# A change to a kernel

A Trainium2 kernel in raw Bass. Each change is traced through the code before it is run; then its result is given, and at the end why.

## The inputs

From the reference program:

~~~python
kernel_name = 'mk_vit_tower_d1_tok_img768_r4_cad461'
~~~

The reference program's inputs, by name, type and shape:

~~~text
x: float32 [64, 3, 96, 96]
L0_tok_ln1_g: float32 [768]
L0_tok_ln1_b: float32 [768]
L0_tok_W_lin: float32 [768, 192]
L0_tok_b_lin: float32 [192]
L0_tok_ln2_g: float32 [192]
L0_tok_ln2_b: float32 [192]
L0_tok_pos_embedding: float32 [1, 37, 192]
L0_tok_cls_token: float32 [1, 1, 192]
L0_attn_Wq: float32 [192, 512]
L0_attn_Wk: float32 [192, 512]
L0_attn_Wv: float32 [192, 768]
L0_attn_Wrk: float32 [32, 512]
L0_attn_r_w_bias: float32 [8, 64]
L0_attn_r_r_bias: float32 [8, 64]
L0_attn_Wo: float32 [768, 192]
L0_attn_bo: float32 [192]
L0_ffn_Wg: float32 [192, 8]
L0_ffn_W1: float32 [8, 192, 768]
L0_ffn_b1: float32 [8, 768]
L0_ffn_W2: float32 [8, 768, 192]
L0_ffn_b2: float32 [8, 192]
~~~

## The kernel

This version passes the check below. Parts that the changes do not touch are left out, as marked.

~~~python
from contextlib import ExitStack
import numpy as np
import concourse.bass as bass
# ... lines 4 to 9 stand in the diff
AX = mybir.AxisListType
B, C, IMG, PATCH = 64, 3, 96, 16
NH = IMG // PATCH
D = 192
T = NH * NH + 1
H, K, V, F = 8, 64, 96, 32
R = 2 * T - 1
E, HID = 8, 4 * D
CAP = int(1.25 * B * T * 2 / E)
EPS = 1e-5
IPG = 3
G = IPG * T
NG = -(-B // IPG)
STEPS = NG // 2
ROWS = NG * G
LAST = B * T - (NG - 1) * G
G2 = 2 * G
KD = D // 2
HB = H // 2
WIDE = 640
SKEW = WIDE - 1
REL_IMG = T * SKEW
SPLIT = 96
PD = C * PATCH * PATCH
PC = PD // 128
XF = NH * PD
ZR = 8
TAIL = 4
XW = D + TAIL
# ... lines 39 to 44 stand in the diff
RT = 8
RANKED = [0, 1, 2, 7, 3, 8, 4, 9, 5, 10, 6]
SLOTS_AFTER = {2: 0, 4: 1, 6: 2, 8: 3, 9: 4, 10: 5, 11: 6, 12: 7, 13: 8}
HALF_ULP = 2.0 ** -25
BIG = 1.0e6
assert NG % 2 == 0 and 36 * WIDE + H * R <= REL_IMG
def head_at(j):
    return j % HB * 2 + j // HB
def is_step(s, n):
    return isinstance(s, int) and s == n
def tile_rows(i):
    return min(128, CAP - 128 * i)
def build(nc, x, ln1_g, ln1_b, W_lin, b_lin, ln2_g, ln2_b, pos_embedding, cls_token,
          Wq, Wk, Wv, Wrk, r_w_bias, r_r_bias, Wo, bo, Wg, W1, b1, W2, b2,
          c_ident, c_block, c_ind, c_pos, c_iota, c_upper, c_real, c_tok, c_blank, out):
    h_dram = nc.dram_tensor("h_tokens", [ROWS, D], F32).ap()
    rel_dram = nc.dram_tensor("rel_scores", [NG * IPG * REL_IMG + WIDE], F32).ap()
    xbuf = nc.dram_tensor("routed_rows", [E * CAP, XW], F32).ap()
    ybuf = nc.dram_tensor("expert_out", [2 * ROWS, D], F32).ap()
# ... lines 64 to 103 stand in the diff
                words = n if dt is F32 else n // 2
                a, at[0] = at[0], at[0] + words
                assert at[0] <= memory.shape[1]
# ... lines 107 to 113 stand in the diff
        qw = piece(128, HB * G2).rearrange("p (m n) -> p m n", m=HB)
        qr = piece(128, HB * G2).rearrange("p (m n) -> p m n", m=HB)
        kT = piece(128, HB * G2).rearrange("p (m n) -> p m n", m=HB)
        v_sb = piece(G, 2 * H * V).rearrange("p (g n) -> p g n", g=2)
        rel = piece(G, 2 * H * R).rearrange("p (g n) -> p g n", g=2)
        relw = piece(G, 2 * H * T).rearrange("p (g n) -> p g n", g=2)
        sc = piece(G, 2 * H * T).rearrange("p (g n) -> p g n", g=2)
        pb = piece(G, 2 * H * G).rearrange("p (g n) -> p g n", g=2)
        pT = piece(G, 2 * H * G).rearrange("p (g n) -> p g n", g=2)
# ... lines 123 to 136 stand in the diff
        posB = piece(128, NH * NH // 2 * D).rearrange("p (j n) -> p j n", j=NH // 2)
# ... lines 138 to 213 stand in the diff
        s_aw = sem("attn_weights_loaded")
        s_set = sem("memsets_done")
        s_setv = sem("dve_consts_done")
        s_gw = sem("gw_done")
        s_mean = sem("colmean_psum")
        s_rkp = sem("rk_psum")
        s_wc = sem("w_centred")
# ... lines 221 to 235 left out
        s_wb = sem("weighted_bias_ready")
# ... lines 237 to 279 left out
        s_bef = sem("before_ready")
        s_cnt = sem("before_counted")
        s_nudge = sem("nudged_prios_ready")
        s_sgn = sem("signs_ready")
        s_own = sem("own_tiles_ready")
        s_pba = sem("prio_rows_ready_act")
        s_xe0 = sem("expert_rows_cleared")
# ... lines 287 to 301 stand in the diff
        s_out = [sem(f"out_stored{p}") for p in range(2)]
        def bc(ap, shape):
# ... lines 304 to 309 stand in the diff
            def load_x(j):
                for f in range(2):
                    for u in range(2):
                        sp.dma_start(wide[64 * u:64 * u + 64, j * XF + f * (XF // 2):j * XF + (f + 1) * (XF // 2)],
                                     x[2 * j + u][:, f * (XF // 2):(f + 1) * (XF // 2)]).then_inc(s_x[j][f], 16)
            sp.dma_start(W_raw[:, :, :], W_lin.rearrange("(c p) d -> p c d", p=128)).then_inc(s_early, 16)
            sp.dma_start(g1[:, :], ln1_g).then_inc(s_early, 16)
            sp.dma_start(bb1[:, :], ln1_b).then_inc(s_early, 16)
            row = lambda ap: ap.rearrange("(a d) -> a d", a=1)
            sp.dma_start(blin[:, :], row(b_lin)).then_inc(s_early, 16)
            sp.dma_start(ident[:, :], c_ident).then_inc(s_early, 16)
            load_x(0)
            load_x(1)
            sp.dma_start(block[:, :], c_block).then_inc(s_const, 16)
            sp.dma_start(ind[:, :], c_ind).then_inc(s_const, 16)
            sp.dma_start(pos_f[:, :], c_pos).then_inc(s_const, 16)
            sp.dma_start(iota8[:, :, :], c_iota[0:G]).then_inc(s_const, 16)
            sp.dma_start(eidx[:, :], c_iota[:, 0, :]).then_inc(s_const, 16)
            sp.dma_start(upper[:, :], c_upper).then_inc(s_const, 16)
            sp.dma_start(real[:, :], c_real).then_inc(s_const, 16)
            sp.dma_start(blank[:, :], c_blank).then_inc(s_const, 16)
            sp.dma_start(g2B[:, :], bc(row(ln2_g), [128, D])).then_inc(s_const, 16)
            sp.dma_start(b2B[:, :], bc(row(ln2_b), [128, D])).then_inc(s_const, 16)
            for n in range(NH):
                src = pos_embedding[0, 1 + n * NH:1 + (n + 1) * NH, :].rearrange("(a t) d -> a (t d)", a=1)
                sp.dma_start(posB[64 * (n % 2):64 * (n % 2) + 64, n // 2, :],
                             bc(src, [64, NH * D])).then_inc(s_const, 16)
            sp.dma_start(clsB[:, 0, :], bc(cls_token[0], [64, D])).then_inc(s_const, 16)
            sp.dma_start(clsB[:, 1, :], bc(pos_embedding[0, 0:1, :], [64, D])).then_inc(s_const, 16)
            load_x(2)
            sp.dma_start(wq[:, :, :], Wq.rearrange("(k p) n -> p k n", k=2)).then_inc(s_aw, 16)
            sp.dma_start(wk[:, :, :], Wk.rearrange("(k p) n -> p k n", k=2)).then_inc(s_aw, 16)
            sp.dma_start(wv[:, :, :], Wv.rearrange("(k p) n -> p k n", k=2)).then_inc(s_aw, 16)
            sp.dma_start(wrk[:, :], Wrk).then_inc(s_aw, 16)
            sp.dma_start(rwb[:, :], r_w_bias).then_inc(s_aw, 16)
            sp.dma_start(rrb[:, :], r_r_bias).then_inc(s_aw, 16)
            sp.dma_start(wo[:, :, :], Wo.rearrange("(c p) d -> p c d", p=128)).then_inc(s_aw, 16)
            sp.dma_start(boB[:, :], bc(row(bo), [G, D])).then_inc(s_aw, 16)
            sp.dma_start(wg[:, :, :], Wg.rearrange("(k p) n -> p k n", k=2)).then_inc(s_aw, 16)
            sp.dma_start(tok[:, :], c_tok).then_inc(s_aw, 16)
# ... lines 350 to 352 left out
            sp.dma_start(xbuf[0:n0].rearrange("(p n) w -> p n w", p=128),
                         bc(blank[:, :].rearrange("p (a w) -> p a w", a=1), [128, n0 // 128, XW])).then_inc(s_fill, 16)
            sp.dma_start(xbuf[n0:E * CAP], blank[0:E * CAP - n0, :]).then_inc(s_fill, 16)
            nz = 2 * ROWS // ZR
            for a in range(0, nz, 128):
                n = min(128, nz - a)
                sp.dma_start(ybuf[a * ZR:(a + n) * ZR].rearrange("(n r) d -> n (r d)", r=ZR),
                             zeros[0:n, :]).then_inc(s_fill, 16)
            if 2 * ROWS % ZR:
                sp.dma_start(ybuf[nz * ZR:2 * ROWS], zeros[0:2 * ROWS % ZR, 0:D]).then_inc(s_fill, 16)
            hv = h_dram[0:B * T, :].rearrange("(b t) d -> b t d", t=T)
            for j in range(NH // 2):
# ... lines 365 to 369 left out
                if j == 0:
                    sp.wait_ge(s_cls, 1)
                    sp.dma_start(hv[:, 0, :], clsP[:, :]).then_inc(s_ho[0], 16)
                    sp.dma_start(h_dram[B * T:ROWS, :], zeros[0:ROWS - B * T, 0:D]).then_inc(s_ho[0], 16)
# ... lines 374 to 376 left out
            for a, b_ in ((0, 2), (2, NG)):
                sp.dma_start(h_all[0:SPLIT, a:b_], hg[0:SPLIT, a:b_]).then_inc(s_h, 16)
                sp.dma_start(h_all[SPLIT:G, a:b_], hg[SPLIT:G, a:b_]).then_inc(s_h, 16)
# ... lines 380 to 382 left out
            def rel_roundtrip(s):
                for g in range(2):
                    base = (2 * s + g) * (IPG * REL_IMG)
# ... lines 386 to 390 left out
                for g in range(2):
                    base = (2 * s + g) * (IPG * REL_IMG) + T - 1
                    sp.wait_ge(s_ro[g], 16 * 6 * (s + 1))
                    if not isinstance(s, int) or s:
                        sp.wait_ge(s_sc[g], s)
                    for p0, p1 in ((0, SPLIT), (SPLIT, G)):
                        sp.dma_start(relw[p0:p1, g, :].rearrange("p (h t) -> p h t", h=H),
                                     rows_of(base + p0 * SKEW, p1 - p0, SKEW).rearrange(
                                         "p (h r) -> p h r", h=H)[:, :, 0:T]).then_inc(s_ri[g], 16)
# ... lines 400 to 410 stand in the diff
                             xbuf[bass.ds(e * CAP, full * 128)].rearrange("(n q) w -> q n w", q=128)
# ... lines 412 to 429 stand in the diff
            def load_y(s, p):
                for k in range(2):
                    for p0, p1 in ((0, SPLIT), (SPLIT, G)):
                        sp.dma_start(ycat[p0:p1, p, k], yv[p0:p1, k, bass.ds(2 * s, 2), :]).then_inc(s_yl[p], 16)
            def store(s, p, groups):
                for g, n in groups:
                    for p0, p1 in ((0, min(n, SPLIT)), (SPLIT, n)):
                        if p1 > p0:
                            sp.dma_start(out[bass.ds((2 * s + g) * G + p0, p1 - p0)],
                                         res[p0:p1, p, g]).then_inc(s_out[p], 16)
# ... lines 440 to 456 left out
        def _(pe):
# ... lines 458 to 464 left out
            pe.matmul(PS[:, 7, 0:D], ones[0:1, :], blin[:, :], start=False, stop=True).then_inc(s_mean, 1)
# ... lines 466 to 639 left out
            for nth, j in enumerate(2 * q + a for q in RANKED for a in range(2)):
                at = PS[0:G, 6 + nth // 2 % 2, j % 2 * E:(j % 2 + 1) * E]
                if j < NG - RT:
                    pe.wait_ge(s_bef, j + 1)
                if nth == 0:
                    pe.wait_ge(s_own, 1)
                if nth % 2 == 0 and nth >= 4:
                    pe.wait_ge(s_slot, nth // 2 - 1)
                if j == NG - RT:
                    pe.wait_ge(s_sgn, 1)
                for i in range(NG):
                    if i == j or j < NG - RT:
                        lhsT = own[:, j, :] if i == j else before[j % 2][:, i, :]
                        last = pe.matmul(at, lhsT, ohb[:, i, :],
                                         start=(j % 2 == 0 and i == 0), stop=True, skip_group_check=True)
                    else:
                        last = pe.matmul(at, sgn[:, j - (NG - RT), i, :], ohh[:, i, :],
                                         start=(j % 2 == 0 and i == 0), stop=True, skip_group_check=True)
                if j >= NG - RT:
# ... lines 659 to 705 stand in the diff
                act.wait_ge(s_tT, u + 1)
                if u >= 2:
                    act.wait_ge(s_tz, u - 1)
                nc.scalar.copy(xTt[:, u % 2, :, :].rearrange("p (a c) n -> p a (c n)", a=2),
                               PS[:, 2 * (u % 2):2 * (u % 2) + 2, 0:384]).then_inc(s_tTa, 1)
            def rows_transposed(s):
                act.wait_ge(s_xTp, s + 1)
                nc.scalar.copy(xT[:, :, :].rearrange("p k n -> p (k n)"), PS[0:KD, 0, 0:2 * G2]).then_inc(s_xT, 1)
            def front(s, first):
                for m2 in range(2):
                    act.wait_ge(s_qp, s * 2 + m2 + 1)
# ... lines 717 to 721 left out
                for g in range(2):
# ... lines 723 to 725 left out
                    nc.scalar.copy(rel[:, g, :].rearrange("p (a n) -> p a n", a=2),
                                   PS[0:G, (6, 0)[g]:(8, 2)[g], 0:HB * R]).then_inc(s_re[g], 1)
# ... lines 728 to 732 left out
            def values(s):
                for g in range(2):
                    act.wait_ge(s_vp[g], s + 1)
                    nc.scalar.copy(v_sb[:, g, :].rearrange("p (a n) -> p a n", a=2),
                                   PS[0:G, 2 * g:2 * g + 2, 0:HB * V]).then_inc(s_v[g], 1)
# ... lines 738 to 744 left out
            def gate(s):
                act.wait_ge(s_xrp, s + 1)
                nc.scalar.copy(xnT[:, :, :].rearrange("p k n -> p (k n)"), PS[0:KD, 2, 0:2 * G2]).then_inc(s_xrT, 1)
# ... lines 748 to 766 left out
            nc.scalar.activation(ex[:, :], ex[:, :], ACT.Exp).then_inc(s_e, 1)
            for b_ in range(3, -(-NG // 4)):
                act.wait_ge(s_pbp, b_ + 1)
                n = min(4, NG - 4 * b_) * G
                last = nc.scalar.copy(prow[:, b_ * 4 * G:b_ * 4 * G + n], PS[0:G, b_, 0:n])
            last.then_inc(s_pba, 1)
            act.wait_ge(s_pba, 1)
            act.wait_ge(s_nudge, 1)
            pcols = prow[:, (NG - RT) * G:].rearrange("p (j n) -> p j n", j=RT)
            for i in range(NG):
                for j0, j1, bias in ((0, i, prio_dn), (i + 1, NG, prio_up)):
                    a, b_ = max(0, j0 - (NG - RT)), j1 - (NG - RT)
                    if b_ > a:
# ... lines 780 to 799 stand in the diff
            def ch(ins):
                dve.drain()
            v.memset(ones[:, :], 1.0)
            v.memset(zeros[:, :], 0.0).then_inc(s_set, 1)
            v.memset(meanw[:, :], 1.0 / PD).then_inc(s_set, 1)
            v.memset(h_all[:, NG:NG + 2, :], 0.0)
            v.memset(onesb[:, :], 1.0)
            v.memset(nhalf[:, :], -0.5).then_inc(s_setv, 1)
# ... lines 808 to 817 left out
            def ln1_end(j):
# ... lines 819 to 822 left out
                v.tensor_scalar(ve1[:, j, :], mv1[:, j, :, 1], EPS, None, ALU.add).then_inc(s_v1, 1)
# ... lines 824 to 833 left out
            def ln2_stats(j):
# ... lines 835 to 841 left out
                v.tensor_scalar(vet[:, j, :], mvt[:, j, :, 1], EPS, None, ALU.add).then_inc(s_v2, 1)
# ... lines 843 to 848 left out
            for j in range(NH // 2):
                dve.wait_ge(s_r1, j + 1)
                for w in range(NH):
                    u = j * NH + w
                    dve.wait_ge(s_tz, u + 1)
                    v.scalar_tensor_tensor(zt[:, j, w, :], PS[:, 4 + u % 4, 0:D], rs1[:, j, w:w + 1], cB[:, :],
                                           ALU.mult, ALU.add).then_inc(s_tze, 1)
# ... lines 856 to 881 left out
            def softmax(s):
                for g in range(2):
# ... lines 884 to 887 left out
                    for i in range(IPG):
                        ins = v.scalar_tensor_tensor(a3, heads(4 + 2 * g, G)[:, :, i * T:(i + 1) * T],
# ... lines 890 to 956 left out
            src = logit[:, :, :]
            for k, (m, ii) in enumerate(((m1, i1), (m2, i2))):
# ... lines 959 to 963 left out
                if k == 0:
                    ch(v.scalar_tensor_tensor(l2[:, :, :], oh[:, 0], -1.0e30, src, ALU.mult, ALU.add))
                    src = l2[:, :, :]
# ... lines 967 to 974 left out
            v.tensor_scalar(prio[:, :], w01[:, 0, :], -0.75, -0.25, ALU.add, ALU.max).then_inc(s_prio, 1)
            dve.wait_ge(s_prio, 1)
            v.tensor_scalar(prio_up[:, :], prio[:, :], HALF_ULP, None, ALU.add)
            v.tensor_scalar(prio_dn[:, :], prio[:, :], -HALF_ULP, None, ALU.add).then_inc(s_nudge, 1)
# ... lines 979 to 989 left out
            for b_ in range(3):
                dve.wait_ge(s_pbp, b_ + 1)
# ... lines 992 to 994 left out
            def compare(j):
                pj = prow[:, j * G:(j + 1) * G]
                if j >= 2:
                    dve.wait_ge(s_cnt, 2 * RANKED.index(j // 2 - 1) + j % 2 + 1)
# ... lines 999 to 1005 left out
            def compare_own():
# ... lines 1007 to 1010 left out
                v.tensor_tensor(own[:, :, :], nudged[:, :, :], bc(prio[:, :].rearrange("p (j a) -> p j a", a=1), [G, NG, G]),
                                ALU.is_lt).then_inc(s_own, 1)
            def slots(nth):
                dve.wait_ge(s_cnt, 2 * nth + 2)
# ... lines 1015 to 1019 left out
                v.scalar_tensor_tensor(keep[:, :, w2], posk[:, :, w2], float(CAP),
                                          bc(real[:, w2].rearrange("p (a g) -> p a g", a=1), [G, 2, 2]),
                                          ALU.is_lt, ALU.mult)
                ch(v.tensor_tensor(slot[:, :, w2], base[:, :, w2], posk[:, :, w2], ALU.add))
                v.scalar_tensor_tensor(sloti[:, :, w2], keep[:, :, w2], -BIG, slot[:, :, w2], ALU.mult,
                                       ALU.add).then_inc(s_slot, 1)
            compare(0)
            compare_own()
            for j in range(1, NG - RT):
                compare(j)
                if j in SLOTS_AFTER:
# ... lines 1031 to 1061 stand in the diff
                if not isinstance(i, int) or i:
                    dve.wait_ge(s_out[p], i * 64)
                v.tensor_tensor(res[:, p], ycat[:, p, 0], h_all[:, bass.ds(2 * s, 2), :], ALU.add).then_inc(s_sum, 1)
            for p in range(2):
                total(p, p, 0)
            with dve.Fori(1, (STEPS - 1) // 2) as i:
                for p in range(2):
# ... lines 1069 to 1071 left out
        def _(pool):
# ... lines 1073 to 1077 left out
            rsqrt(rs1[:, 0, :], ve1[:, 0, :]).then_inc(s_r1, 1)
            pool.wait_ge(s_const, 16 * N_CONST)
            p_.tensor_tensor(clsP[:, :], clsB[:, 0, :], clsB[:, 1, :], ALU.add).then_inc(s_cls, 1)
            rows = lambda b_: bc(b_[:, :].rearrange("p (a d) -> p a d", a=1), [128, NH, D])
            for j in range(NH // 2):
                pv = posB[:, j, :].rearrange("p (w d) -> p w d", w=NH)
                p_.tensor_tensor(pv, pv, rows(b2B), ALU.add).then_inc(s_pos, 1)
            for j in range(NH // 2):
                if j + 1 < NH // 2:
                    pool.wait_ge(s_v1, j + 2)
                    rsqrt(rs1[:, j + 1, :], ve1[:, j + 1, :]).then_inc(s_r1, 1)
                pool.wait_ge(s_v2, j + 1)
                rsqrt(rst[:, j, :], vet[:, j, :]).then_inc(s_r2, 1)
# ... lines 1091 to 1094 left out
                p_.tensor_tensor(zt[:, j], zt[:, j], posB[:, j, :].rearrange("p (w d) -> p w d", w=NH),
                                 ALU.add).then_inc(s_ht, 1)
            pool.wait_ge(s_aw, 16 * N_AW)
            def ln1(s):
                pool.wait_ge(s_va, s + 1)
                rsqrt(rs[:, :], ve[:, :]).then_inc(s_ra, 1)
            def bias(s):
                pool.wait_ge(s_xn, s + 1)
                hs = h_all[:, bass.ds(2 * s, 2), :]
                p_.tensor_tensor(hs, hs, bc(boB[:, :].rearrange("p (a d) -> p a d", a=1), [G, 2, D]),
                                 ALU.add).then_inc(s_hb, 1)
            def ln2(s):
                for g in range(2):
                    pool.wait_ge(s_vb[g], s + 1)
                    rsqrt(rs2[:, g:g + 1], ve2[:, g:g + 1]).then_inc(s_rb[g], 1)
                for g in range(2):
                    pool.wait_ge(s_xr[g], s + 1)
                    p_.tensor_copy(xr_all[:, 2 * s + g, 0:D], xn2[:, g, :]).then_inc(s_xrc[g], 1)
            ln1(0)
            bias(0)
            ln1(1)
            with pool.Fori(1, STEPS) as s:
                ln2(s - 1)
                bias(s)
                ln1(s + 1)
# ... lines 1120 to 1125 stand in the diff
                if nth % 2 == 0:
                    pool.wait_ge(s_slot, nth // 2 + 1)
                for k in range(2):
                    p_.indirect_dma_start(xbuf, bass.IndirectOffsetOnAxis(ap=sloti[:, k, g:g + 1], axis=0),
# ... lines 1130 to 1136 stand in the diff
                for n in range(NT):
                    last = p_.tensor_scalar(wb2[:, p, n, :], b2s[:, p, :], wsel[:, p, n:n + 1], None, ALU.mult)
                last.then_inc(s_wb, 1)
                pool.wait_ge(s_di, e + 1)
                for n in range(NT):
                    r = tile_rows(n)
                    pool.wait_ge(s_ye, e * NT + n + 1)
                    p_.indirect_dma_start(ybuf, bass.IndirectOffsetOnAxis(ap=dsti[0:r, p, n:n + 1], axis=0),
                                          ye[0:r, p, n, :], None, bounds_check=2 * ROWS - 1,
                                          oob_is_err=False).then_inc(s_ys[p], 16)
# ... lines 1147 to 1152 left out
def constants():
    f = np.float32
    r = np.arange(G)
    block = (r[:, None] // T == r[None, :] // T).astype(f)
    ind = (r[:, None] // T == np.arange(IPG)[None, :]).astype(f)
# ... lines 1158 to 1163 left out
    tok = (np.arange(NG)[None, :] * G + r[:, None]).astype(f)
    blank = np.zeros((128, XW), f)
# ... lines 1166 to 1183 left out
        elif name in ("L0_tok_ln1_g", "L0_tok_ln1_b"):
# ... lines 1185 to 1191 left out
        args.append(nc.dram_tensor(name, a.shape, mybir.dt.from_np(a.dtype), kind="ExternalInput").ap())
# ... lines 1193 to 1196 left out
~~~

## The check

Each version is built for the chip and then run in the instruction-level simulator with its race detector on. The run must end, and the outputs must be finite and agree with the reference within bounds. A version can fail by a data race, a semaphore race, a deadlock, NaN or inf, wrong values, a read of memory that it has not written, or a refusal by the build. The simulator fills memory that was never written with NaN and refuses most reads of bytes that still belong to an earlier tile.

## Change 1, to the kernel above

~~~diff
--- before.py
+++ after.py
@@ -4,6 +4,7 @@
 from concourse import mybir
 F32 = mybir.dt.float32
 BF16 = mybir.dt.bfloat16
+F32R = mybir.dt.float32r
 I32 = mybir.dt.int32
 ALU = mybir.AluOpType
 ACT = mybir.ActivationFunctionType
@@ -39,6 +40,7 @@
 NT = -(-CAP // 128)
 HALF = CAP // 2
 HC = HID // 128
+NARROW_FREE = 3 * HID + HC * D
 N_EARLY, N_CONST, N_AW = 5, 18, 10
 UNITS = NH * NH // 2
 N_FILL = 2 + -(-(2 * ROWS // ZR) // 128) + (2 * ROWS % ZR > 0)
@@ -64,40 +66,53 @@
     with ExitStack() as ctx:
         def sb(name, shape, dt=F32):
             return ctx.enter_context(nc.sbuf_tensor(name, shape, dt))
+        phase = ctx.enter_context(ExitStack())
+        def early(name, shape, dt=F32):
+            return phase.enter_context(nc.sbuf_tensor(name, shape, dt))
         def sem(name):
             return ctx.enter_context(nc.semaphore(name))
         PS = ctx.enter_context(nc.psum_tensor("PS", [128, 8, 512], F32))
         ident = sb("ident", [128, 128])
-        block = sb("block", [G, G])
-        ind = sb("ind", [G, IPG])
-        pos_f = sb("pos_f", [F, R])
-        iota8 = sb("iota8", [G, 2, E])
-        upper = sb("upper", [G, G])
-        real = sb("real", [G, NG])
-        tok = sb("tok", [G, NG])
         eidx = sb("eidx", [128, E])
-        blank = sb("blank", [128, XW])
-        ones = sb("ones", [128, 128])
-        zeros = sb("zeros", [128, ZR * D])
-        meanw = sb("meanw", [128, 128])
-        g1 = sb("g1", [128, PC])
-        bb1 = sb("bb1", [128, PC])
-        blin = sb("blin", [1, D])
-        cB = sb("cB", [128, D])
-        g2B = sb("g2B", [128, D])
-        b2B = sb("b2B", [128, D])
-        clsB = sb("clsB", [64, 2, D])
-        clsP = sb("clsP", [64, D])
-        wq = sb("wq", [KD, 2, H * K])
-        wk = sb("wk", [KD, 2, H * K])
-        wv = sb("wv", [KD, 2, H * V])
-        wrk = sb("wrk", [F, H * K])
-        rk = sb("rk", [128, HB, R])
-        rwb = sb("rwb", [128, HB])
-        rrb = sb("rrb", [128, HB])
-        wo = sb("wo", [128, HC, D])
-        boB = sb("boB", [G, D])
-        wg = sb("wg", [KD, 2, E])
+        h_all = sb("h_all", [G, NG + 2, D])
+        b1s = sb("b1s", [128, 2, HC])
+        b2s = sb("b2s", [128, 2, D])
+        first = sb("first", [128, 2, NT])
+        wsel = sb("wsel", [128, 2, NT])
+        wtmp = sb("wtmp", [128, 2, NT])
+        dst = sb("dst", [128, 2, NT])
+        dsti = sb("dsti", [128, 2, NT], I32)
+        narrow = early("narrow", [128, 60 * D])
+        wide = early("wide", [128, (NH // 2) * XF])
+        block = early("block", [G, G])
+        ind = early("ind", [G, IPG])
+        pos_f = early("pos_f", [F, R])
+        iota8 = early("iota8", [G, 2, E])
+        upper = early("upper", [G, G])
+        real = early("real", [G, NG])
+        tok = early("tok", [G, NG])
+        blank = early("blank", [128, XW])
+        ones = early("ones", [128, 128])
+        zeros = early("zeros", [128, ZR * D])
+        meanw = early("meanw", [128, 128])
+        g1 = early("g1", [128, PC])
+        bb1 = early("bb1", [128, PC])
+        blin = early("blin", [1, D])
+        cB = early("cB", [128, D])
+        g2B = early("g2B", [128, D])
+        b2B = early("b2B", [128, D])
+        clsB = early("clsB", [64, 2, D])
+        clsP = early("clsP", [64, D])
+        wq = early("wq", [KD, 2, H * K])
+        wk = early("wk", [KD, 2, H * K])
+        wv = early("wv", [KD, 2, H * V])
+        wrk = early("wrk", [F, H * K])
+        rk = early("rk", [128, HB, R])
+        rwb = early("rwb", [128, HB])
+        rrb = early("rrb", [128, HB])
+        wo = early("wo", [128, HC, D])
+        boB = early("boB", [G, D])
+        wg = early("wg", [KD, 2, E])
         def carve(memory):
             at = [0]
             def piece(parts, n, dt=F32):
@@ -107,7 +122,6 @@
                 v = memory[0:parts, a:a + words]
                 return v if dt is F32 else v.bitcast(dt)
             return piece
-        wide = sb("wide", [128, (NH // 2) * XF])
         xv = wide[:, :].rearrange("p (j w f) -> p j w f", j=NH // 2, w=NH)
         piece = carve(wide)
         xT = piece(KD, 2 * G2).rearrange("p (k n) -> p k n", k=2)
@@ -123,14 +137,8 @@
         o_sb = piece(G, 2 * H * V).rearrange("p (g n) -> p g n", g=2)
         oT = piece(128, 2 * HC * G).rearrange("p (g n) -> p g n", g=2)
         piece = carve(wide)
-        hT = [piece(128, HC * CAP).rearrange("p (c n) -> p c n", c=HC) for _ in range(2)]
-        piece = carve(wide)
         prow = piece(G, ROWS)
         sgn = piece(G, RT * ROWS, BF16).rearrange("p (j i n) -> p j i n", j=RT, i=NG)
-        piece = carve(wide)
-        ycat = piece(G, 8 * D).rearrange("p (a b c d) -> p a b c d", a=2, b=2, c=2)
-        res = piece(G, 4 * D).rearrange("p (a c d) -> p a c d", a=2, c=2)
-        narrow = sb("narrow", [128, 60 * D])
         piece = carve(narrow)
         W_raw = piece(128, PC * D).rearrange("p (c d) -> p c d", c=PC)
         W_cen = piece(128, PC * D).rearrange("p (c d) -> p c d", c=PC)
@@ -138,76 +146,76 @@
         xTt = piece(128, 2 * 6 * 128).rearrange("p (a c n) -> p a c n", a=2, c=6)
         zt = piece(128, UNITS * D).rearrange("p (j w d) -> p j w d", j=NH // 2, w=NH)
         piece = carve(narrow)
-        xe = piece(128, 2 * NT * XW).rearrange("p (a n w) -> p a n w", a=2, n=NT)
-        xeT_memory = piece(128, 2 * CAP)
-        xeT = xeT_memory[0:KD].rearrange("p (k n) -> p k n", k=2)
-        w1s = piece(KD, 4 * HID).rearrange("p (a k n) -> p a k n", a=2, k=2)
-        w2s = piece(128, 2 * HC * D).rearrange("p (a c d) -> p a c d", a=2, c=HC)
-        ye_memory = piece(128, 2 * NT * D)
-        ye = ye_memory.rearrange("p (a n d) -> p a n d", a=2, n=NT)
-        wb2_memory = sb("wb2", [128, 2 * NT * D])
-        wb2 = wb2_memory[:, :].rearrange("p (a n d) -> p a n d", a=2, n=NT)
-        before = [carve(m)(G, ROWS, BF16).rearrange("p (i n) -> p i n", i=NG) for m in (ye_memory, wb2_memory)]
-        own = carve(xeT_memory)(G, ROWS, BF16).rearrange("p (j n) -> p j n", j=NG)
-        bn1 = sb("bn1", [128, NH // 2, NH, 2, 6])
-        mv1 = sb("mv1", [128, NH // 2, NH, 2])
-        ve1 = sb("ve1", [128, NH // 2, NH])
-        rs1 = sb("rs1", [128, NH // 2, NH])
-        bnt = sb("bnt", [128, NH // 2, NH, 6])
-        mvt = sb("mvt", [128, NH // 2, NH, 2])
-        vet = sb("vet", [128, NH // 2, NH])
-        rst = sb("rst", [128, NH // 2, NH])
-        nhalf = sb("nhalf", [128, NH])
-        h_all = sb("h_all", [G, NG + 2, D])
-        xr_all = sb("xr_all", [G, NG, XW])
-        xn = sb("xn", [G, 2, D])
-        xn2 = sb("xn2", [G, 2, D])
-        xnT = sb("xnT", [KD, 2, G2])
-        st = sb("st", [G, 6])
-        mv = sb("mv", [G, 2, 2])
-        ve = sb("ve", [G, 2])
-        rs = sb("rs", [G, 2])
-        st2 = sb("st2", [G, 6])
-        mv2 = sb("mv2", [G, 2, 2])
-        ve2 = sb("ve2", [G, 2])
-        rs2 = sb("rs2", [G, 2])
-        mx = sb("mx", [G, 2, H])
-        rsum = sb("rsum", [G, 2, H])
-        rinv = sb("rinv", [G, 2, H])
-        logit = sb("logit", [G, NG, E])
-        m1 = sb("m1", [G, NG])
-        m2 = sb("m2", [G, NG])
-        i1 = sb("i1", [G, NG])
-        i2 = sb("i2", [G, NG])
-        oh = sb("oh", [G, 2, NG, E])
-        ohb = sb("ohb", [G, NG, E], BF16)
-        tmp8 = sb("tmp8", [G, NG, E])
-        l2 = sb("l2", [G, NG, E])
-        ex = sb("ex", [G, NG])
-        w01 = sb("w01", [G, 2, NG])
-        prio = sb("prio", [G, NG])
-        prio_up = sb("prio_up", [G, NG])
-        prio_dn = sb("prio_dn", [G, NG])
-        nudged = sb("nudged", [G, NG, G])
-        lower_by = sb("lower_by", [G, G])
-        ohh = sb("ohh", [G, NG, E], BF16)
-        ohn = sb("ohn", [G, NG, E], BF16)
-        ohs = sb("ohs", [G, E])
-        ohsb = sb("ohsb", [G, E], BF16)
-        onesb = sb("onesb", [G, G], BF16)
-        base = sb("base", [G, 2, NG])
-        tmp4 = sb("tmp4", [G, 2, 2, E])
-        posk = sb("posk", [G, 2, NG])
-        keep = sb("keep", [G, 2, NG])
-        slot = sb("slot", [G, 2, NG])
-        sloti = sb("sloti", [G, 2, NG], I32)
-        b1s = sb("b1s", [128, 2, HC])
-        b2s = sb("b2s", [128, 2, D])
-        first = sb("first", [128, 2, NT])
-        wsel = sb("wsel", [128, 2, NT])
-        wtmp = sb("wtmp", [128, 2, NT])
-        dst = sb("dst", [128, 2, NT])
-        dsti = sb("dsti", [128, 2, NT], I32)
+        piece(G, NARROW_FREE)
+        nudged = piece(G, ROWS).rearrange("p (j n) -> p j n", j=NG)
+        own = piece(G, ROWS, BF16).rearrange("p (j n) -> p j n", j=NG)
+        before = [piece(G, ROWS, BF16).rearrange("p (i n) -> p i n", i=NG) for _ in range(2)]
+        bn1 = early("bn1", [128, NH // 2, NH, 2, 6])
+        mv1 = early("mv1", [128, NH // 2, NH, 2])
+        ve1 = early("ve1", [128, NH // 2, NH])
+        rs1 = early("rs1", [128, NH // 2, NH])
+        bnt = early("bnt", [128, NH // 2, NH, 6])
+        mvt = early("mvt", [128, NH // 2, NH, 2])
+        vet = early("vet", [128, NH // 2, NH])
+        rst = early("rst", [128, NH // 2, NH])
+        nhalf = early("nhalf", [128, NH])
+        xr_all = early("xr_all", [G, NG, XW])
+        xn = early("xn", [G, 2, D])
+        xn2 = early("xn2", [G, 2, D])
+        xnT = early("xnT", [KD, 2, G2])
+        st = early("st", [G, 6])
+        mv = early("mv", [G, 2, 2])
+        ve = early("ve", [G, 2])
+        rs = early("rs", [G, 2])
+        st2 = early("st2", [G, 6])
+        mv2 = early("mv2", [G, 2, 2])
+        ve2 = early("ve2", [G, 2])
+        rs2 = early("rs2", [G, 2])
+        mx = early("mx", [G, 2, H])
+        rsum = early("rsum", [G, 2, H])
+        rinv = early("rinv", [G, 2, H])
+        logit = early("logit", [G, NG, E])
+        m1 = early("m1", [G, NG])
+        m2 = early("m2", [G, NG])
+        i1 = early("i1", [G, NG])
+        i2 = early("i2", [G, NG])
+        oh = early("oh", [G, 2, NG, E])
+        ohb = early("ohb", [G, NG, E], BF16)
+        tmp8 = early("tmp8", [G, NG, E])
+        l2 = early("l2", [G, NG, E])
+        ex = early("ex", [G, NG])
+        w01 = early("w01", [G, 2, NG])
+        prio = early("prio", [G, NG])
+        prio_up = early("prio_up", [G, NG])
+        prio_dn = early("prio_dn", [G, NG])
+        lower_by = early("lower_by", [G, G])
+        ohh = early("ohh", [G, NG, E], BF16)
+        ohn = early("ohn", [G, NG, E], BF16)
+        ohs = early("ohs", [G, E])
+        ohsb = early("ohsb", [G, E], BF16)
+        onesb = early("onesb", [G, G], BF16)
+        base = early("base", [G, 2, NG])
+        tmp4 = early("tmp4", [G, 2, 2, E])
+        posk = early("posk", [G, 2, NG])
+        keep = early("keep", [G, 2, NG])
+        slot = early("slot", [G, 2, NG])
+        sloti = early("sloti", [G, 2, NG], I32)
+        phase.close()
+        w1r = sb("w1r", [128, 3, HID])
+        w2r = sb("w2r", [128, HC, D])
+        xe = sb("xe", [128, 2, NT, XW])
+        w1h = sb("w1h", [128, 3, HID], F32R)
+        w1l = sb("w1l", [128, 2, HID], F32R)
+        w2h = sb("w2h", [128, HC, D], F32R)
+        w2l = sb("w2l", [128, HC, D], F32R)
+        xeT = sb("xeT", [128, 3, CAP], F32R)
+        hTh = sb("hTh", [128, HC, CAP], F32R)
+        hTl = sb("hTl", [128, HC, CAP], F32R)
+        hf = sb("hf", [128, 2, CAP])
+        ye = sb("ye", [128, 2, NT, D])
+        wb2 = sb("wb2", [128, 2, NT, D])
+        ycat = sb("ycat", [G, 2, 2, 2, D])
+        res = sb("res", [G, 2, 2, D])
         s_const = sem("const_loaded")
         s_early = sem("tok_weights_loaded")
         s_x = [[sem(f"x_loaded{j}_{f}") for f in range(2)] for j in range(NH // 2)]
@@ -287,15 +295,23 @@
         s_slot = sem("slots_ready")
         s_sct = sem("rows_scattered")
         s_ex = [sem(f"expert_rows_loaded{p}") for p in range(2)]
-        s_ew = [sem(f"expert_weights_loaded{p}") for p in range(2)]
+        s_eb = [sem(f"expert_biases_loaded{p}") for p in range(2)]
+        s_w1r = sem("w1_loaded")
+        s_w2r = sem("w2_loaded")
+        s_w1h = sem("w1_high")
+        s_w1l = sem("w1_low")
+        s_w2h = sem("w2_high")
+        s_w2l = sem("w2_low")
         s_xep = sem("xeT_psum")
-        s_xea = sem("xeT_evac_act")
-        s_xed = sem("xeT_evac_dve")
+        s_xeh = sem("xeT_high")
+        s_xel = sem("xeT_low")
         s_hp = sem("hidden_psum")
         s_hg = sem("hidden_ready")
+        s_hl = sem("hidden_low_ready")
         s_yp = sem("y_psum")
         s_ye = sem("y_scaled")
         s_di = sem("dest_ready")
+        s_zw = sem("w1_low_zeros")
         s_ys = [sem(f"y_scattered{p}") for p in range(2)]
         s_yl = [sem(f"y_loaded{p}") for p in range(2)]
         s_sum = sem("sum_ready")
@@ -304,6 +320,8 @@
             return ap.to_broadcast(shape)
         def heads(bank, n):
             return PS[0:G, bank:bank + 2, :].rearrange("p a (h t) -> p (a h) t", h=HB)[:, :, 0:n]
+        def both_banks(bank):
+            return PS[:, bank:bank + 2, :].rearrange("p a n -> p (a n)")[:, 0:CAP]
         blk = ctx.enter_context(nc.Block())
         @blk.sync
         def _(sp):
@@ -400,11 +418,19 @@
             rel_roundtrip(0)
             with sp.Fori(1, STEPS) as s:
                 rel_roundtrip(s)
-            def load_weights(e, p):
-                sp.dma_start(w1s[:, p], W1[bass.ds(e, 1)].rearrange("a (k p) n -> p (a k) n", k=2)).then_inc(s_ew[p], 16)
-                sp.dma_start(w2s[:, p], W2[bass.ds(e, 1)].rearrange("a (c p) d -> p (a c) d", p=128)).then_inc(s_ew[p], 16)
-                sp.dma_start(b1s[:, p], b1[bass.ds(e, 1)].rearrange("a p c -> p (a c)")).then_inc(s_ew[p], 16)
-                sp.dma_start(b2s[:, p], bc(b2[bass.ds(e, 1)], [128, D])).then_inc(s_ew[p], 16)
+            def load_w1(e):
+                w = W1[bass.ds(e, 1)]
+                half = w.rearrange("a (c p) n -> p (a c) n", p=64)
+                sp.dma_start(w1r[:, 0, :], w.rearrange("a d n -> d (a n)")[0:128]).then_inc(s_w1r, 16)
+                sp.dma_start(w1r[0:64, 1, :], half[:, 0, :]).then_inc(s_w1r, 16)
+                sp.dma_start(w1r[64:128, 1, :], half[:, 2, :]).then_inc(s_w1r, 16)
+                sp.dma_start(w1r[:, 2, :], w.rearrange("a d n -> d (a n)")[64:192]).then_inc(s_w1r, 16)
+            def load_w2(e):
+                sp.dma_start(w2r[:, :, :], W2[bass.ds(e, 1)].rearrange("a (c p) d -> p (a c) d", p=128)
+                             ).then_inc(s_w2r, 16)
+            def load_biases(e, p):
+                sp.dma_start(b1s[:, p], b1[bass.ds(e, 1)].rearrange("a p c -> p (a c)")).then_inc(s_eb[p], 16)
+                sp.dma_start(b2s[:, p], bc(b2[bass.ds(e, 1)], [128, D])).then_inc(s_eb[p], 16)
             def load_rows(e, p):
                 full = CAP // 128
                 sp.dma_start(xe[:, p, 0:full],
@@ -412,18 +438,34 @@
                              ).then_inc(s_ex[p], 16)
                 sp.dma_start(xe[0:CAP - full * 128, p, full],
                              xbuf[bass.ds(e * CAP + full * 128, CAP - full * 128)]).then_inc(s_ex[p], 16)
+            load_w1(0)
+            load_w2(0)
             for p in range(2):
-                load_weights(p, p)
+                load_biases(p, p)
             sp.wait_ge(s_sct, 16 * 2 * NG)
             sp.wait_ge(s_xe0, 1)
             for p in range(2):
                 load_rows(p, p)
-            with sp.Fori(1, E // 2) as i:
-                for p in range(2):
-                    e = i * 2 + p
-                    sp.wait_ge(s_ye, NT * (e - 1))
-                    load_weights(e, p)
-                    load_rows(e, p)
+            def load_next(e, p, more):
+                sp.wait_ge(s_w1h, e)
+                sp.wait_ge(s_w1l, e)
+                load_w1(e)
+                sp.wait_ge(s_w2h, e)
+                sp.wait_ge(s_w2l, e)
+                load_w2(e)
+                if more:
+                    sp.wait_ge(s_di, e)
+                    sp.wait_ge(s_xep, e)
+                    load_rows(e + 1, 1 - p)
+                    sp.wait_ge(s_hg, e * HC)
+                    sp.wait_ge(s_wb, e)
+                    load_biases(e + 1, 1 - p)
+            load_next(1, 1, True)
+            with sp.Fori(1, E // 2 - 1) as i:
+                load_next(i * 2, 0, True)
+                load_next(i * 2 + 1, 1, True)
+            load_next(E - 2, 0, True)
+            load_next(E - 1, 1, False)
             yv = ybuf.rearrange("(k g p) d -> p k g d", k=2, p=G)
             for p in range(2):
                 sp.wait_ge(s_ys[p], 16 * NT * (E // 2))
@@ -659,47 +701,64 @@
                     pe.matmul(at, onesb[:, :], ohsb[:, :], start=False, stop=True, skip_group_check=True)
                     last = pe.matmul(at, onesb[:, :], ohn[:, j, :], start=False, stop=True, skip_group_check=True)
                 last.then_inc(s_cnt, 1)
-            def expert(i2, p, first):
-                e = i2 * 2 + p
+            def expert_rows(e, p, i2):
                 pe.wait_ge(s_ex[p], i2 * 32 + 32)
                 for k in range(2):
                     for i in range(NT):
                         n = tile_rows(i)
-                        last = pe.transpose(PS[0:KD, 2 * k + i // 4, 128 * (i % 4):128 * (i % 4) + n],
-                                            xe[0:n, p, i, k * KD:(k + 1) * KD], ident[0:n, 0:n])
+                        last = pe.transpose(PS[:, 2 * k + i // 4, 128 * (i % 4):128 * (i % 4) + n],
+                                            xe[0:n, p, i, k * 64:k * 64 + 128], ident[0:n, 0:n])
                 last.then_inc(s_xep, 1)
-                pe.wait_ge(s_ew[p], i2 * 64 + 64)
-                pe.wait_ge(s_xea, e + 1)
-                pe.wait_ge(s_xed, e + 1)
-                per = 2 * HC
+            def hidden(e, first):
+                pe.wait_ge(s_xeh, e + 1)
+                pe.wait_ge(s_xel, e + 1)
+                pe.wait_ge(s_w1h, e + 1)
+                pe.wait_ge(s_w1l, e + 1)
+                if first:
+                    pe.wait_ge(s_zw, 1)
+                else:
+                    pe.wait_ge(s_ye, e * NT)
                 for c in range(HC):
+                    if c >= 2:
+                        pe.wait_ge(s_hg, e * HC + c - 1)
+                    w = slice(c * 128, (c + 1) * 128)
                     for n in range(2):
-                        u = 2 * c + n
-                        bank = 4 + u % 4
-                        if u >= 4:
-                            pe.wait_ge(s_hg, e * per + u - 3)
-                        elif u < 2 and not first:
-                            pe.wait_ge(s_ye, e * NT - 1 + u)
-                        for k in range(2):
-                            last = pe.matmul(PS[:, bank, 0:HALF], w1s[:, p, k, c * 128:(c + 1) * 128],
-                                             xeT[:, k, n * HALF:(n + 1) * HALF], start=(k == 0), stop=(k == 1))
-                        last.then_inc(s_hp, 1)
+                        blocks = [(w1h[:, b_, w], b_) for b_ in range(3)] + [(w1l[:, b_, w], b_) for b_ in range(2)]
+                        for nth, (lhsT, b_) in enumerate(blocks):
+                            last = pe.matmul(PS[:, 4 + 2 * (c % 2) + n, 0:HALF], lhsT,
+                                             xeT[:, b_, n * HALF:(n + 1) * HALF],
+                                             start=(nth == 0), stop=(nth == len(blocks) - 1))
+                    last.then_inc(s_hp, 1)
+            def results(e):
+                pe.wait_ge(s_w2h, e + 1)
+                pe.wait_ge(s_w2l, e + 1)
+                pe.wait_ge(s_hg, e * HC + HC)
+                pe.wait_ge(s_hl, e * HC + HC)
                 for i in range(NT):
                     bank = 4 + i % 4
                     n = tile_rows(i)
                     if i >= 4:
                         pe.wait_ge(s_ye, e * NT + i - 3)
-                    else:
-                        pe.wait_ge(s_hg, e * per + per)
                     for c in range(HC):
-                        last = pe.matmul(PS[0:n, bank, 0:D], hT[p][:, c, 128 * i:128 * i + n], w2s[:, p, c, :],
-                                         start=(c == 0), stop=(c == HC - 1))
+                        at = slice(128 * i, 128 * i + n)
+                        pe.matmul(PS[0:n, bank, 0:D], hTh[:, c, at], w2h[:, c, :], start=(c == 0), stop=False)
+                        pe.matmul(PS[0:n, bank, 0:D], hTh[:, c, at], w2l[:, c, :], start=False, stop=False)
+                        last = pe.matmul(PS[0:n, bank, 0:D], hTl[:, c, at], w2h[:, c, :], start=False,
+                                         stop=(c == HC - 1))
                     last.then_inc(s_yp, 1)
-            for p in range(2):
-                expert(0, p, p == 0)
-            with pe.Fori(1, E // 2) as i:
-                for p in range(2):
-                    expert(i, p, False)
+            expert_rows(0, 0, 0)
+            hidden(0, True)
+            expert_rows(1, 1, 0)
+            results(0)
+            with pe.Fori(0, E // 2 - 1) as i:
+                hidden(i * 2 + 1, False)
+                expert_rows(i * 2 + 2, 0, i + 1)
+                results(i * 2 + 1)
+                hidden(i * 2 + 2, False)
+                expert_rows(i * 2 + 3, 1, i + 1)
+                results(i * 2 + 2)
+            hidden(E - 1, False)
+            results(E - 1)
         @blk.scalar
         def _(act):
             for u in range(UNITS):
@@ -780,20 +839,43 @@
                         last = nc.scalar.activation(sgn[:, a:b_, i, :], pcols[:, a:b_, :], ACT.Sign,
                                                     bias=bias[:, i:i + 1], scale=-1.0)
             last.then_inc(s_sgn, 1)
-            def expert(e, p):
+            def w1_high(e):
+                act.wait_ge(s_w1r, e * 64 + 64)
+                act.wait_ge(s_hp, e * HC) if not is_step(e, 0) else None
+                nc.scalar.copy(w1h[:, :, :], w1r[:, :, :]).then_inc(s_w1h, 1)
+            def rows_high(e):
                 act.wait_ge(s_xep, e + 1)
                 for k in range(2):
-                    last = nc.scalar.copy(xeT[:, k, 512:CAP], PS[0:KD, 2 * k + 1, 0:CAP - 512])
-                last.then_inc(s_xea, 1)
+                    last = nc.scalar.copy(xeT[:, k, :], both_banks(2 * k))
+                last.then_inc(s_xeh, 1)
+            def expert(e, p, i2, first):
+                act.wait_ge(s_w2r, e * 16 + 16)
+                if not first:
+                    act.wait_ge(s_yp, e * NT)
+                nc.scalar.copy(w2h[:, :, :], w2r[:, :, :]).then_inc(s_w2h, 1)
+                act.wait_ge(s_eb[p], i2 * 32 + 32)
                 for c in range(HC):
-                    for n in range(2):
-                        act.wait_ge(s_hp, e * (2 * HC) + 2 * c + n + 1)
-                        nc.scalar.activation(hT[p][:, c, n * HALF:(n + 1) * HALF], PS[:, 4 + (2 * c + n) % 4, 0:HALF],
-                                             ACT.Gelu, bias=b1s[:, p, c:c + 1]).then_inc(s_hg, 1)
-            with act.Fori(0, E // 2) as i:
-                for p in range(2):
-                    act.wait_ge(s_ew[p], i * 64 + 64)
-                    expert(i * 2 + p, p)
+                    act.wait_ge(s_hp, e * HC + c + 1)
+                    src = PS[:, 4 + 2 * (c % 2):6 + 2 * (c % 2), 0:HALF]
+                    if not first or c >= 2:
+                        act.wait_ge(s_hl, e * HC + c - 1)
+                    nc.scalar.activation(hf[:, c % 2, :].rearrange("p (a n) -> p a n", a=2), src, ACT.Gelu,
+                                         bias=b1s[:, p, c:c + 1])
+                    nc.scalar.activation(hTh[:, c, :].rearrange("p (a n) -> p a n", a=2), src, ACT.Gelu,
+                                         bias=b1s[:, p, c:c + 1]).then_inc(s_hg, 1)
+            act.wait_ge(s_cnt, NG)
+            w1_high(0)
+            rows_high(0)
+            expert(0, 0, 0, True)
+            rows_high(1)
+            w1_high(1)
+            with act.Fori(0, E // 2 - 1) as i:
+                for p in (1, 0):
+                    e = i * 2 + 2 - p
+                    expert(e, p, i + 1 - p, False)
+                    rows_high(e + 1)
+                    w1_high(e + 1)
+            expert(E - 1, 1, E // 2 - 1, False)
         @blk.vector
         def _(dve):
             v = nc.vector
@@ -1031,31 +1113,61 @@
                     slots(SLOTS_AFTER[j])
             for nth in range(len(SLOTS_AFTER), NG // 2):
                 slots(nth)
-            def expert(e, p, i):
-                dve.wait_ge(s_xep, e + 1)
-                for k in range(2):
-                    last = v.tensor_copy(xeT[:, k, 0:512], PS[0:KD, 2 * k, 0:512])
-                last.then_inc(s_xed, 1)
+            def w1_low(e):
+                dve.wait_ge(s_w1h, e + 1)
+                v.tensor_tensor(w1l[:, 0, :], w1r[:, 0, :], w1h[:, 0, :].bitcast(F32), ALU.subtract)
+                v.tensor_tensor(w1l[64:128, 1, :], w1r[64:128, 2, :], w1h[64:128, 2, :].bitcast(F32),
+                                ALU.subtract).then_inc(s_w1l, 1)
+            def rows_low(e, p):
+                dve.wait_ge(s_xeh, e + 1)
+                v.tensor_tensor(xeT[:, 2, :], both_banks(2), xeT[:, 1, :].bitcast(F32), ALU.subtract)
+                v.tensor_tensor(xeT[0:64, 1, :], both_banks(0)[0:64], xeT[0:64, 0, :].bitcast(F32),
+                                ALU.subtract).then_inc(s_xel, 1)
+            def routing(e, p, i):
                 t = lambda n: xe[:, p, :, D + n]
                 ch(v.tensor_scalar(first[:, p, :], t(2), eidx[:, bass.ds(e, 1)], None, ALU.is_equal))
                 ch(v.tensor_tensor(wtmp[:, p, :], first[:, p, :], t(0), ALU.mult))
                 ch(v.tensor_scalar(first[:, p, :], first[:, p, :], -1.0, 1.0, ALU.mult, ALU.add))
+                v.scalar_tensor_tensor(dst[:, p, :], first[:, p, :], float(ROWS), t(3), ALU.mult, ALU.add)
                 ch(v.tensor_tensor(wsel[:, p, :], first[:, p, :], t(1), ALU.mult))
                 v.tensor_tensor(wsel[:, p, :], wsel[:, p, :], wtmp[:, p, :], ALU.add).then_inc(s_wsel, 1)
-                ch(v.scalar_tensor_tensor(dst[:, p, :], first[:, p, :], float(ROWS), t(3), ALU.mult, ALU.add))
-                dve.wait_ge(s_ys[p], i * (16 * NT)) if not isinstance(i, int) or i else None
+                if not is_step(i, 0):
+                    dve.wait_ge(s_ys[p], i * (16 * NT))
                 v.tensor_copy(dsti[:, p, :], dst[:, p, :]).then_inc(s_di, 1)
+            def hidden_low(e, first):
+                dve.wait_ge(s_w2h, e + 1)
+                v.tensor_tensor(w2l[:, :, :], w2r[:, :, :], w2h[:, :, :].bitcast(F32), ALU.subtract
+                                ).then_inc(s_w2l, 1)
+                for c in range(HC):
+                    dve.wait_ge(s_hg, e * HC + c + 1)
+                    v.tensor_tensor(hTl[:, c, :], hf[:, c % 2, :], hTh[:, c, :].bitcast(F32), ALU.subtract
+                                    ).then_inc(s_hl, 1)
+            def results(e, p):
                 dve.wait_ge(s_wb, e + 1)
                 for n in range(NT):
                     dve.wait_ge(s_yp, e * NT + n + 1)
                     r = tile_rows(n)
                     v.scalar_tensor_tensor(ye[0:r, p, n, :], PS[0:r, 4 + n % 4, 0:D], wsel[0:r, p, n:n + 1],
                                            wb2[0:r, p, n, :], ALU.mult, ALU.add).then_inc(s_ye, 1)
-            for p in range(2):
-                expert(p, p, 0)
-            with dve.Fori(1, E // 2) as i:
-                for p in range(2):
-                    expert(i * 2 + p, p, i)
+            v.memset(w1l[0:64, 1, :].bitcast(F32), 0.0).then_inc(s_zw, 1)
+            w1_low(0)
+            rows_low(0, 0)
+            routing(0, 0, 0)
+            hidden_low(0, True)
+            rows_low(1, 1)
+            routing(1, 1, 0)
+            w1_low(1)
+            results(0, 0)
+            with dve.Fori(0, E // 2 - 1) as i:
+                for p in (1, 0):
+                    e = i * 2 + 2 - p
+                    hidden_low(e, False)
+                    rows_low(e + 1, 1 - p)
+                    routing(e + 1, 1 - p, i + 1)
+                    w1_low(e + 1)
+                    results(e, p)
+            hidden_low(E - 1, False)
+            results(E - 1, 1)
             def total(s, p, i):
                 dve.wait_ge(s_yl[p], i * 64 + 64)
                 ch(v.tensor_tensor(ycat[:, p, 0], ycat[:, p, 0], ycat[:, p, 1], ALU.add))
@@ -1120,6 +1232,7 @@
             ln2(STEPS - 1)
             for c in s_xrc:
                 pool.wait_ge(c, STEPS)
+            pool.wait_ge(s_own, 1)
             p_.memset(xe[:, :, :, :], 0.0).then_inc(s_xe0, 1)
             pool.wait_ge(s_fill, 16 * N_FILL)
             for nth, g in enumerate(2 * q + a for q in RANKED for a in range(2)):
@@ -1130,7 +1243,7 @@
                                           xr_all[:, g, :], None, bounds_check=E * CAP - 1,
                                           oob_is_err=False).then_inc(s_sct, 16)
             def expert(e, p):
-                pool.wait_ge(s_ew[p], 64 * (e // 2 + 1))
+                pool.wait_ge(s_eb[p], 32 * (e // 2 + 1))
                 pool.wait_ge(s_wsel, e + 1)
                 if e >= 2:
                     pool.wait_ge(s_ye, NT * (e - 1))
~~~

### Trace

1. The diff in order.
   - Adds `F32R` and `NARROW_FREE`.
   - Moves most tensors into `phase`, closed before the new expert tensors are allocated.
   - Re-carves `narrow` for `nudged`, `own` and `before`, dropping the old carved `hT`, `xe`, `ycat` and similar.
   - Replaces the `s_ew`, `s_xea` and `s_xed` semaphores; adds `both_banks`.
   - SP: `load_w1`, `load_w2`, `load_biases`, `load_next`.
   - PE: `expert_rows`, `hidden`, `results` on banks 0-3 and 4-7, software pipelined.
   - ACT: `w1_high`, `rows_high`, double Gelu into `hf` and `hTh`.
   - DVE: `w1_low`, `rows_low`, `routing`, `hidden_low`, `results`, and a memset of `w1l`.
   - Pool: `wait_ge(s_own, 1)` before the `xe` memset; `s_eb` waits.

2. Sizes. T=37, G=111, NG=22, ROWS=2442, CAP=740, NT=6, HALF=370, HC=6. Byte offsets from the start of `narrow`, which has 46080 bytes and is followed by `wide` to 101376: `w1r` 0, `w2r` 9216, `xe` 13824, `w1h` 23232, `w1l` 32448, `w2h` 38592, `w2l` 43200, `xeT` 47808, `hTh` 56688, `hTl` 74448, `hf` 92208, `ye` 98128, `wb2` 107344, `ycat` 116560, `res` 122704 to 125776. Padding would shift these by a few bytes only. The early total loses the separate `wb2` and `nudged`, so space shrinks.

3. Does the reused memory get overwritten while live? `NARROW_FREE` is 3456 words, 13824 bytes, so `w1r` and `w2r` lie below `nudged`. Their first DMAs follow `rel_roundtrip` on SP, behind the token phase through the chain of h stores and loads and `s_ro`. `nudged` is 13824-23592, `own` to 28476, `before` to 33360 and 38244.
   - Of these, `xe` overlaps only `nudged`; `own` is its last reader and raises `s_own`, for which Pool now waits.
   - `w1h` covers the end of `nudged`, `own` and `before`: ACT does `act.wait_ge(s_cnt, NG)`, and PE raises `s_cnt` 22 times, the last after all its reads.
   - The DVE memset of `w1l[0:64, 1]`, at 35520, meets `before[1]`; the last `slots(10)` waited for `s_cnt` 22.
   - `w2h` follows `s_cnt` on ACT; `w2l` waits for `s_w2h`.

4. `prow` is 46080-55848 and `sgn` ends at 94920, so `w2l`, `xeT`, `hTh` and `hTl` cover them. ACT's and DVE's reads of `prow` precede, and `sgn` reads end with `s_cnt`. `ye` covers constants up to `zeros`; `wb2` covers `zeros` to `wq`. Fill DMAs read `blank` and `zeros`, but Pool waits for `s_fill` before scattering, SP waits for `s_sct` before rows, and PE waits for `s_ex`, so `s_yp` and `s_wsel` are behind them. `xr_all` is allocated after `wv`, beyond 125776, so nothing overwrites it while scatters read. Closed.

5. Does the three-block product compute the right sum? Transposes give rows 0-127 in banks 0-1 and 64-191 in banks 2-3. ACT fills `xeT` blocks 0 and 1 with the rounded values. DVE first writes block 2 = low of 64-191, reading block 1, and then overwrites `xeT[0:64, 1]` with the low part of 0-63. Weights: block 0 rows 0-127, block 1 rows 0-63 and 128-191, block 2 rows 64-191. `w1l[:, 0]` is low of 0-127; `w1l[64:128, 1]` is low of 128-191, taken from `w1r[64:128, 2]`; `w1l[0:64, 1]` is zero. High×high, low×high and high×low each occur once. The zero half is never rewritten. Correct.

6. Could the in-place block order be a same-engine hazard? The first subtract reads block 1, the second writes part of it: read before write on DVE, which the Trainium skill describes as strict FIFO. All pairs of SBUF inputs start in the same quadrant (0 or 64), so the skill's VectorE hang condition is not met. In `routing`, the drain after `wsel` also settles `dst` before `dsti` reads it; first elements are drained before use.

7. First experts by hand. PE: rows 0, hidden 0, rows 1, results 0, hidden 1. ACT: w1 high, rows 0, expert 0, rows 1, w1 high 1. Expert 0 needs `s_hp` 1-6, and hidden c≥2 needs `s_hg` c-1; `s_hl` from DVE follows each `s_hg`. SP `load_next(1)` needs `s_w1h` 1 and `s_w1l` 1, given before hidden 0; then `s_w2h` 1 and `s_w2l` 1. `w1_high(1)` needs `s_w1r` 128, so it proceeds. DVE `results(0)` follows `w1_low(1)`, and hidden 1 waits for `s_ye` 6. No cycle.

8. Middle, i=0: ACT expert 1 waits for `s_w2r` 32 and `s_yp` 6. `rows_high(2)` needs `s_xep` 3, after hidden 1 and `s_ex[0]` 64; SP gave these rows after `s_di` 1 and `s_xep` 1. `routing(2)` waits for `s_ys[0]` 96: Pool's expert 0 scatters need `s_di` 1 and `s_ye` 6, already given. `load_next(2)` needs `s_hg` 6 and `s_wb` 1 from the earlier call. End: SP covers 2-5 in the loop, then 6 and 7; PE hidden 1-6, then 7; ACT and DVE likewise.

9. Reuse of single buffers. `w1h` of e+1 waits for `s_hp` (e+1)·6, and PE had already waited for `s_w1l`. `xeT` of e+1 waits for `s_xep`, raised after `hidden(e)` on PE. `hTh` and `w2h` wait for `s_yp`. `hf`: c=0 waits for `s_hl` 6e-1, the previous c=4, the same slot. Banks 0-3 are rewritten only after `s_xeh` and `s_xel`; banks 4-7 after `s_ye` or `s_hg`. `wsel` is rewritten after `results(e-2)`, itself behind `s_wb`. `b1s` and `b2s` reload after `s_hg` and `s_wb`.

10. Semaphore mixing: each reload on `s_w1r`, `s_w2r`, `s_ex` and `s_eb` starts only after signals from consumers that waited for the full earlier count. No shared partial counts.

11. Legality. The PSUM reads through `both_banks` span banks 0-1 or 2-3 contiguously, one PSUM input each; matmul N is 370 or 192, within one bank. Matmul operands are both `F32R` and written by ACT or DVE as `F32R`, except the zero half, written through `bitcast(F32)`; zero needs no rounding, but the Trainium skill does not say whether a producer check would object. The split-precision error is small against fp32.

12. Weighing: no ordering or value fault was found. The riskiest access is the reuse of `before` and `own` by `w1h` and `w1l`, closed by `act.wait_ge(s_cnt, NG)` and the last `slots`. The remaining doubt is a build check on `F32R`. The forecast is a pass.

Verdict before the run: it passes the check (chance of passing: 77 in 100).

### Result

The version failed with a data race.

~~~text
RaceCondition: Single-core race (core 0)
WRITE(xeT) without proper synchronization with prior op READ(xeT) which is DVE instruction #700, but this WRITE is only synchronized with DVE instructions through #696.
Prior Instruction I-3878 : DVE TensorTensor wait:S[xeT_high]>=1 out=[dt.float32r@xeT_set+1480:[[2220, 128], [1, 740]]] in=[dt.float32@PS_set+1024:[[4096, 128], [1, 740]], dt.float32@xeT_set+740:[[2220, 128], [1, 740]]] op=AluOpType.subtract 
Current Instruction I-3879 : DVE TensorTensor out=[dt.float32r@xeT_set+740:[[2220, 64], [1, 740]]] in=[dt.float32@PS_set:[[4096, 64], [1, 740]], dt.float32@xeT_set:[[2220, 64], [1, 740]]] op=AluOpType.subtract  update:S[xeT_low]++1
~~~

## Trying a fix

Both instructions named are DVE subtracts of `rows_low`. I-3878 reads `xeT` block 1 (offset 740, 128 partitions) and writes block 2 (offset 1480); I-3879 writes block 1 again on 64 partitions. That write overlaps the earlier read on partitions 0-63. Nothing stands between them: `dve.wait_ge(s_xeh, e + 1)` comes before the first, `s_xel` is raised only by the second, and the message has the write synchronized only through #696, short of #700. The change's pair of `v.tensor_tensor` lines sets this off; step 6 took queue order as completion. The repair must make the first subtract finish before the second writes. The order cannot be swapped, because block 2 needs the high part. `ch`, which calls `dve.drain()`, supplies this. `w1_low` writes disjoint places, and `routing` drains between its dependent steps.

~~~diff
--- before.py
+++ after.py
@@ -1121,5 +1121,5 @@
             def rows_low(e, p):
                 dve.wait_ge(s_xeh, e + 1)
-                v.tensor_tensor(xeT[:, 2, :], both_banks(2), xeT[:, 1, :].bitcast(F32), ALU.subtract)
+                ch(v.tensor_tensor(xeT[:, 2, :], both_banks(2), xeT[:, 1, :].bitcast(F32), ALU.subtract))
                 v.tensor_tensor(xeT[0:64, 1, :], both_banks(0)[0:64], xeT[0:64, 0, :].bitcast(F32),
                                 ALU.subtract).then_inc(s_xel, 1)
~~~

The drain completes the read of block 1 before its low half is overwritten, at every call of `rows_low`, inside the loop and outside. It changes no count, space or wait, so it brings no cycle. The `F32R` version has already built and reached the first expert. What remains is a fault hidden behind this one: a later reuse of an early tensor, or the accuracy of the split products. Neither shows in the printed lines, so a pass is likely. Chance of passing: 83 in 100.

The patched version passed the check.

The run confirms that the drain between the two subtracts is enough, and that the race hid no second fault in this check. The patched version was not run on a chip. The patch cures the fault at every call of `rows_low`. It keeps the three-block product whole. The printed code shows no other place to mend.

## Why change 1 failed

Before the change, DVE's part of `xeT` was a plain `v.tensor_copy` out of PSUM, so no DVE instruction of that part overwrote bytes of `xeT` that its neighbour read. For the two DVE subtracts the race check did not count queue order. The Trainium skill's PSUM page says a drain waits for the engine to go fully idle.

A chip's harm is unsettled: the first subtract would likely have read its inputs first (not run).

The trace in hindsight. Step 6 went wrong, on exactly the faulting pair: "The first subtract reads block 1, the second writes part of it: read before write on DVE, which the Trainium skill describes as strict FIFO." Strict FIFO describes the queue. It was taken for completion order, without a check for a wait or drain between the two lines.

The printed code showed the convention. In `routing`, `ch(v.tensor_tensor(wtmp[:, p, :], first[:, p, :], t(0), ALU.mult))` reads `first`, and the next line overwrites `first`; a drain stands between them.

Step 6's remarks on `dst` and `first` hold, and the byte offsets of steps 2 to 4 recount correctly. Step 4 leaves out that `hf`, from 92208, also meets the end of `sgn` at 94920; the `s_cnt` wait on ACT covers it. Step 12's "no ordering or value fault was found" rests on step 6 and falls with it, and the access it calls riskiest is not the one that failed. Its doubt about a build check on `F32R` did not come true: the build reached the simulator, and the patched version keeps those lines.

To carry over. When a change makes a VectorE instruction overwrite bytes that an earlier VectorE instruction reads, look for a drain or semaphore wait between the two; queue order alone does not satisfy this race check.
